# A change to a kernel

A Trainium2 kernel in Tile. Each change is traced through the code before it is run; then its result is given, and at the end why.

## The inputs

From the reference program:

~~~python
kernel_name = 'mk_gnn_ffn_d2_gnn_r8_8cd1f0'
~~~

The reference program's inputs, by name, type and shape:

~~~text
x: float32 [6250, 256]
src: int32 [206250]
dst: int32 [206250]
L0_gnn_W: float32 [256, 256]
L0_gnn_a_left: float32 [8, 32]
L0_gnn_a_right: float32 [8, 32]
L0_ffn_W_gat: float32 [256, 16]
L0_ffn_att_src: float32 [4, 4]
L0_ffn_att_dst: float32 [4, 4]
L0_ffn_b_gat: float32 [16]
L0_ffn_ln_gamma: float32 [16]
L0_ffn_ln_beta: float32 [16]
L0_ffn_W1: float32 [4, 256, 512]
L0_ffn_b1: float32 [4, 512]
L0_ffn_W2: float32 [4, 512, 256]
L0_ffn_b2: float32 [4, 256]
L0_ffn_edge_index: int32 [2, 131072]
L1_gnn_weight: float32 [4, 256, 64]
L1_gnn_att_src: float32 [1, 4, 64]
L1_gnn_att_dst: float32 [1, 4, 64]
L1_gnn_bias: float32 [256]
L1_ffn_router_w: float32 [8, 256]
L1_ffn_w1: float32 [8, 682, 256]
L1_ffn_w2: float32 [8, 256, 682]
L1_ffn_w3: float32 [8, 682, 256]
~~~

## The kernel

This version passes the check below. Parts that the changes do not touch are left out, as marked.

~~~python
import numpy as np
import concourse.bass as bass
import concourse.tile as tile
from concourse import mybir
from concourse.bass_isa import ReduceOp
from concourse.masks import make_identity
from concourse._compat import with_exitstack
F32 = mybir.dt.float32
F16 = mybir.dt.float16
BF = mybir.dt.bfloat16
I32 = mybir.dt.int32
F32R = mybir.dt.float32r
U8 = mybir.dt.uint8
AF = mybir.ActivationFunctionType
OP = mybir.AluOpType
AX = mybir.AxisListType
ENG = mybir.EngineType
PSUM = bass.MemoryType.PSUM
DRAM = bass.MemoryType.DRAM
P = 128
N = 6250
D = 256
NT = (N + P - 1) // P
# ... lines 24 to 29 left out
TMAX = 32
def rows_of(t):
    return P if t < NT - 1 else LAST
def advanced(steps):
    if hasattr(steps, "send"):
        try:
            next(steps)
# ... lines 37 to 39 left out
def finished(steps):
    while hasattr(steps, "send"):
        steps = advanced(steps)
    return steps
def staggered(works):
    active = []
    works = iter(works)
    more = True
    while more or active:
        for w in list(active):
            if next(w, "done") == "done":
                active.remove(w)
        w = next(works, None) if more else None
        if w is None:
            more = False
        elif next(w, "done") != "done":
            active.append(w)
class ChunkSort:
    def __init__(s, bd, tag, cols, tc_cols, cap):
        nc = bd.nc
        s.bd, s.tag, s.cols, s.tcc, s.cap = bd, tag, cols, tc_cols, cap
# ... lines 61 to 74 left out
    def prepare(s, key, row, pool, q):
# ... lines 76 to 80 left out
        while n0 < per:
# ... lines 82 to 88 left out
        for c0 in range(0, s.cols, step):
# ... lines 90 to 93 left out
            q.dma_start(ri[:, :n], row[:, c0:c0 + n])
# ... lines 95 to 110 left out
    def sort(s):
        for c in range(len(s.chunks)):
            yield from s.chunk(c)
        s.send()
    def send(s):
# ... lines 116 to 121 left out
        nc.scalar.copy(E, po[:2 * NT, :W])
# ... lines 123 to 141 left out
    def chunk(s, c):
        bd, nc = s.bd, s.bd.nc
# ... lines 144 to 157 left out
        C = bd.sort.tile([TMAX, 2, NT], F16, name="sc", bufs=2)[:n]
        nc.scalar.copy(C, pc[:n, None, :NT].to_broadcast([n, 2, NT]))
# ... lines 160 to 189 left out
        slot = bd.sort.tile([P, TMAX], F16, name="ss", bufs=2)[:, :n]
        nc.scalar.copy(slot, pn[:, :n])
# ... lines 192 to 210 left out
class Builder:
    def __init__(s, tc):
        s.tc, s.nc = tc, tc.nc
        s.tended, s.pace = [], 1
        s.held, s.may_hold = 0, 1
    def tend(s):
        for _ in range(s.pace):
            for f in list(s.tended):
                if next(f, "done") == "done":
                    s.tended.remove(f)
    def ps(s, tag, bufs=None):
# ... lines 222 to 240 left out
class Attention:
    def __init__(s, bd, tag, H, C, self_loop, T, K, keep, part=F32, until=None):
        s.bd, s.tag, s.H, s.C, s.self_loop, s.T, s.K = bd, tag, H, C, self_loop, T, K
        s.part, s.parts = part, {F32: 1, F32R: 2, BF: 3}[part]
        s.F = H * C
        s.R = s.F + 2 * H
        s.table = bd.dram.tile([NPAD, s.R], F32, name=f"table_{tag}")
# ... lines 248 to 253 left out
        bd, nc, F, H = s.bd, s.bd.nc, s.F, s.H
# ... lines 255 to 269 left out
    def project(s, b, xt, row):
        bd, nc, F, H, R = s.bd, s.bd.nc, s.F, s.H, s.R
        while bd.held >= bd.may_hold:
# ... lines 273 to 275 left out
        for k in range(2):
            nc.tensor.matmul(ph[:, :R + H], xt[:, k, :], s.w[:, k, :], start=(k == 0), stop=(k == 1))
        yield
        nc.scalar.copy(row, ph[:, :R])
        nc.vector.tensor_copy(s.elr[:, b, 0, :], ph[:, F:F + H])
        nc.vector.tensor_copy(s.elr[:, b, 1, :], ph[:, R:R + H])
        bd.held -= 1
    def shifts(s, pool):
        bd, nc, H = s.bd, s.bd.nc, s.H
# ... lines 285 to 319 left out
    def run(s, load_list, begin, finish, bg, quota, ready=None):
        bd, nc, H, F, R, K, C = s.bd, s.bd.nc, s.H, s.F, s.R, s.K, s.C
        pool = bd.att
        groups = []
        for b in range(NT):
            n = s.tiles(b) + (1 if s.self_loop else 0)
            for k0 in range(0, n, K):
                groups.append((b, k0, min(K, n - k0), k0 + K >= n))
# ... lines 328 to 330 left out
        def hook():
            bd.tend()
            owed[0] += quota
            while owed[0] >= 1.0:
                owed[0] -= 1.0
                if next(bg, "done") == "done":
                    break
        def gather(i):
            if i >= len(groups):
                return
            b, k0, kn, _ = groups[i]
            if b not in lists:
                lists[b] = load_list(b)
                lists.pop(b - 5, None)
            if k0 == 0 and b + 1 < NT and b + 1 not in lists:
                lists[b + 1] = load_list(b + 1)
            idx, _ = lists[b]
            g = pool.tile([P, K, R], F32, name="g", bufs=ahead)
# ... lines 349 to 356 left out
        def selectors(i):
            if not 0 <= i < len(groups):
                return
            b, k0, kn, _ = groups[i]
# ... lines 361 to 366 left out
        def turned(i):
# ... lines 368 to 372 left out
            for a in range(0, kn, per):
# ... lines 374 to 380 left out
                nc.scalar.copy(selt[:, a:a + m, :].rearrange("p k e -> p (k e)"), pt[:, :m * P])
            st[i]["selt"] = selt
        def targets(i):
            if not 0 <= i < len(groups):
                return
            b, _, kn, _ = groups[i]
            selt = st[i].pop("selt")
# ... lines 388 to 393 left out
        def terms(i):
            if not 0 <= i < len(groups):
                return
            kn, g, pe = groups[i][2], st[i]["g"], st[i].pop("pe")
            e2 = pool.tile([P, K, 2 * H], F32, name="e2", bufs=2)
            e = pool.tile([P, K, H], F32, name="e", bufs=2)
            nc.vector.tensor_tensor(e2[:, :kn], g[:, :kn, F:R],
# ... lines 401 to 404 left out
        def messages(i):
# ... lines 406 to 411 left out
            if s.parts == 2:
                first = pool.tile([P, K, F + H], s.part, name="part0", bufs=2)
                nc.scalar.copy(first[:, :kn], g[:, :kn, :F + H])
                st[i]["parts"] = [first]
        def split(i):
# ... lines 417 to 424 left out
            if s.parts == 2:
                p = pool.tile([P, K, F + H], s.part, name="part1", bufs=2)
                nc.vector.tensor_sub(p[:, :kn, :F + H], now, parts[0][:, :kn])
                parts.append(p)
            while len(parts) < s.parts:
# ... lines 430 to 435 left out
                parts.append(p)
        pa = [None]
        def sums(i):
# ... lines 439 to 449 left out
            st.pop(i)
            if last:
                bd.tended.append(finish(b, pa[0]))
# ... lines 453 to 477 left out
COLS_F = E_F // P
T_G = (35, 29)
T_F = (17, 15)
# ... lines 481 to 487 left out
def listed_kernel(ctx, tc, a, out, trouble):
    nc = tc.nc
    bd = Builder(tc)
    bd.trouble = trouble
    nc.vector.memset(trouble, 0.0)
    const = ctx.enter_context(tc.tile_pool(name="const", bufs=1))
    bd.dram = ctx.enter_context(tc.tile_pool(name="dram", bufs=1, space=DRAM))
    bd.psum = ctx.enter_context(tc.tile_pool(name="psum", bufs=1, space=PSUM))
    bd.ps_bufs = {"pa": 2, "pt": 2, "pe": 1}
    bd.ident = const.tile([P, P], F32, name="ident")
    make_identity(nc, bd.ident)
    bd.idents = {F32: bd.ident}
    for dt in (F32R, BF):
        bd.idents[dt] = const.tile([P, P], dt, name=f"ident_{dt}")
        nc.vector.tensor_copy(bd.idents[dt], bd.ident)
    bd.iota = const.tile([P, P], F32, name="iota")
    nc.gpsimd.iota(bd.iota, pattern=[[1, P]], base=0, channel_multiplier=0,
                   allow_small_or_imprecise_dtypes=True)
    bd.below = const.tile([P, P], F32, name="below")
    nc.gpsimd.iota(bd.below, pattern=[[1, P]], base=0, channel_multiplier=-1,
                   allow_small_or_imprecise_dtypes=True)
    nc.vector.tensor_scalar(bd.below, bd.below, 0.0, None, op0=OP.is_gt)
    bd.ones = const.tile([P, P], F32, name="ones")
# ... lines 511 to 514 left out
    before = const.tile([P, 8, 8], F32, name="before")
    nc.gpsimd.iota(before, pattern=[[1, 8], [-1, 8]], base=0, channel_multiplier=0,
                   allow_small_or_imprecise_dtypes=True)
    nc.vector.tensor_scalar(before, before, 0.0, None, op0=OP.is_gt)
    x_d = bd.dram.tile([NPAD, D], F32, name="x_d")
    def load_x(b0, nb, pool, name, bufs):
        t = pool.tile([P, nb, D], F32, name=name, bufs=bufs)
        nc.sync.dma_start(t, x_d[b0 * P:(b0 + nb) * P, :].rearrange("(t p) d -> p t d", p=P))
        return t
    def store_x(t, b0, nb):
        nc.sync.dma_start(x_d[b0 * P:(b0 + nb) * P, :].rearrange("(t p) d -> p t d", p=P), t)
    def rsqrt(r, var, t):
# ... lines 527 to 531 left out
        for _ in range(3):
# ... lines 533 to 538 left out
    def stats(x, pool, nb, bufs=3):
# ... lines 540 to 552 left out
        yield from rsqrt(r, var, t)
        return mv, r
    def normed(x, pool, name, bufs):
        mv, r = yield from stats(x[:, None, :], pool, 1)
        xh = pool.tile([P, D], F32, name=name, bufs=bufs)
        nc.vector.tensor_scalar(xh, x, mv[:, 0, 0:1], r[:, 0:1], op0=OP.subtract, op1=OP.mult)
        return xh
    def transposed(xh, dst, tag="w"):
        pt = bd.ps(tag)
        for c in range(2):
            nc.tensor.transpose(pt[:, c * P:(c + 1) * P], xh[:, c * P:(c + 1) * P], bd.ident)
        nc.scalar.copy(dst, pt[:, :2 * P].rearrange("p (c n) -> p c n", c=2))
# ... lines 565 to 582 left out
    small = ctx.enter_context(tc.tile_pool(name="small", bufs=1))
    with tc.tile_pool(name="mid", bufs=1) as mid:
        att1 = Attention(bd, "l1", 4, 64, False, T_G, 5, small, F32R, mid)
        xT = mid.tile([P, 2, NPAD], F32, name="xT")
        attf = Attention(bd, "f0", 4, 4, True, T_F, 9, mid, BF)
        with tc.tile_pool(name="lists", bufs=1) as bd.lists, tc.tile_pool(name="l0", bufs=1) as l0, \
                tc.tile_pool(name="psum_l0", bufs=1, space=PSUM) as bd.psum_w:
            bd.zero = l0.tile([P, 512], I32, name="zero")
            nc.vector.memset(bd.zero, 0)
            by_ffn = ChunkSort(bd, "ffn", COLS_F, TMAX, T_F[0] * P)
# ... lines 593 to 596 left out
            with tc.tile_pool(name="pro", bufs=1) as pro:
# ... lines 598 to 621 left out
                def find_starts():
# ... lines 623 to 639 left out
                    run = pro.tile([NT + 1, 1], F32, name="run")
                    nc.vector.tensor_scalar(run, ph[:NT + 1, 0:1], -1.0, 0.0, op0=OP.add, op1=OP.max)
                    run_i = pro.tile([NT + 1, 1], I32, name="run_i")
                    nc.vector.tensor_copy(run_i, run)
# ... lines 644 to 661 left out
                    nc.vector.scalar_tensor_tensor(start, run, float(SUB), cnt, op0=OP.mult, op1=OP.add)
# ... lines 663 to 682 left out
                def first(t):
                    t0, i = t // 7 * 7, t % 7
                    if i == 0:
                        rows[t0] = pro.tile([P, 7, att0.R], F32, name="rows", bufs=2)
# ... lines 687 to 691 left out
                    xh = pro.tile([P, D], F32, name="xh0", bufs=4)
                    nc.vector.tensor_scalar(xh, xg[t0][:, i, :], mv[:, i, 0:1], r[:, i:i + 1],
# ... lines 694 to 696 left out
                    if t0 + 7 < NT:
                        for _ in range(4):
# ... lines 699 to 702 left out
                    xt = pro.tile([P, 2, P], F32, name="xt0", bufs=4)
                    transposed(xh, xt, "pt")
                    yield
                    yield
                    yield from att0.project(t, xt, rows[t0][:, i, :])
# ... lines 708 to 711 left out
                attf.weights(a["f0_w_in"], a["f0_w_out"], a["f0_att"], pro, nc.scalar)
                att1.weights(a["l1_w_in"], a["l1_w_out"], a["l1_att"], pro, nc.scalar)
# ... lines 714 to 735 left out
            def sort_all():
                yield from by_ffn.prepare(a["ffn_dst"], a["ffn_src"], bd.sort, nc.sync)
                yield from by_ffn.sort()
                yield from by_src.prepare(a["gkey"], a["grow"], bd.sort, nc.sync)
                yield from by_src.sort()
            with tc.tile_pool(name="sort", bufs=1) as bd.sort, tc.tile_pool(name="att0", bufs=1) as bd.att:
# ... lines 742 to 744 left out
                def begin0(b):
                    x0[b] = load_x(b, 1, bd.att, "x0", 3)
                def finish0(b, pa):
                    xb = x0.pop(b)[:, 0, :]
# ... lines 749 to 756 left out
                    nc.vector.tensor_add(x1, x1, xb)
                    store_x(x1[:, None, :], b, 1)
                    yield
                    xh = yield from normed(x1, bd.att, "xh", 2)
                    yield
                    dst_t = xT[:, :, b * P:(b + 1) * P]
                    transposed(xh, dst_t)
                    yield
                    row = bd.att.tile([P, attf.R], F32, name="row", bufs=2)
                    yield from attf.project(b, dst_t, row)
                    nc.sync.dma_start(attf.table[b * P:(b + 1) * P, :], row)
                sorting = sort_all()
                att0.run(load_sorted, begin0, finish0, sorting, 0.96)
                finished(sorting)
                while bd.tended:
                    bd.tend()
                for cs, att in ((by_ffn, attf), (by_src, att1)):
                    note_any(bd.sort, cs.indicators(att.T[1] * P, bd.sort), f"lost_{cs.tag}")
        def load_list(cs, att, deep):
            T_most = att.T[0]
            def load(b):
                T = att.tiles(b)
                raw = bd.att.tile([P, 2, T_most], I32, name="raw", bufs=deep)
                nc.sync.dma_start(raw[:, :, :T], bass.AP(
                    tensor=cs.lst.tensor, offset=cs.lst.offset + b * cs.stride,
                    ap=[[T, P], [NT * cs.stride, 2], [1, T]]))
                hi = bd.att.tile([P, T_most], I32, name="hi", bufs=deep // 2)
                nc.vector.tensor_single_scalar(hi[:, :T], raw[:, 1, :T], 7, op=OP.bitwise_and)
                pl = bd.att.tile([P, T_most], I32, name="pl", bufs=deep // 2)
                nc.vector.tensor_single_scalar(pl[:, :T], raw[:, 1, :T], 3, op=OP.arith_shift_right)
                nc.vector.scalar_tensor_tensor(hi[:, :T], hi[:, :T], 1024.0, raw[:, 0, :T],
                                               op0=OP.mult, op1=OP.add)
                place = bd.att.tile([P, T_most + 1], F32, name="place", bufs=deep + 1)
                nc.vector.tensor_scalar(place[:, :T], pl[:, :T], -1.0, None, op0=OP.add)
                nc.vector.tensor_copy(place[:, T:T + 1], own)
                idx = bd.att.tile([P, T_most], I32, name="idx", bufs=deep + 1)
                nc.vector.tensor_scalar(idx[:, :T], hi[:, :T], -1.0, float(NO_ROW),
                                        op0=OP.mult, op1=OP.add)
                return idx, place
            return load
        def top_two(pool, s, nb, E, bufs=4):
            shape = [P, nb, E, E]
            cmp = pool.tile(shape, F32, name="cmp", bufs=bufs)
            eq = pool.tile(shape, F32, name="eq", bufs=bufs)
            above = pool.tile([P, nb, E], F32, name="above", bufs=4)
            other = s[:, :, None, :].to_broadcast(shape)
            self_ = s[:, :, :, None].to_broadcast(shape)
            nc.vector.tensor_tensor(eq, other, self_, op=OP.is_equal)
            nc.vector.tensor_tensor(cmp, other, self_, op=OP.is_gt)
            yield
            nc.vector.tensor_tensor(eq, eq, before[:, None, :E, :E].to_broadcast(shape), op=OP.mult)
            yield
            nc.vector.tensor_add(cmp, cmp, eq)
            yield
            nc.vector.tensor_reduce(above, cmp, axis=AX.X, op=OP.add)
            yield
            return above
        def exp_from_top(pool, s, nb, E):
            m = pool.tile([P, nb], F32, name="smax", bufs=4)
            nc.vector.tensor_reduce(m, s, axis=AX.X, op=OP.max)
            yield
            ex = pool.tile([P, nb, E], F32, name="ex", bufs=4)
            nc.vector.tensor_sub(ex, s, m[:, :, None].to_broadcast([P, nb, E]))
            nc.scalar.activation(ex, ex, AF.Exp)
            yield
            return ex
        def over_sum(pool, v, nb, E, plus):
            s = pool.tile([P, nb], F32, name="esum", bufs=4)
            nc.vector.tensor_reduce(s, v, axis=AX.X, op=OP.add)
            yield
            if plus:
                nc.vector.tensor_scalar(s, s, plus, None, op0=OP.add)
                yield
            nc.vector.reciprocal(s, s)
            yield
            nc.vector.tensor_tensor(v, v, s[:, :, None].to_broadcast([P, nb, E]), op=OP.mult)
            yield
        E0, FF0 = 4, 512
        with tc.tile_pool(name="f0", bufs=1) as f0, tc.tile_pool(name="attf", bufs=1) as bd.att, \
                tc.tile_pool(name="psum_f0", bufs=1, space=PSUM) as bd.psum_w:
            bd.ps_bufs.update(w=3)
            bd.ahead = 5
            w1 = [f0.tile([P, E0, 2, FF0], F32R, name=f"w1_{j}") for j in range(2)]
            w2 = [f0.tile([P, E0, 4, D], F32R, name=f"w2_{j}") for j in range(2)]
            b1 = f0.tile([P, E0, 4], F32, name="b1")
            b2 = f0.tile([E0, D], F32, name="b2")
            nc.scalar.dma_start(b1, a["f0_b1"])
            nc.scalar.dma_start(b2, a["f0_b2"])
            b_gat = everywhere(f0, a["f0_b_gat"], "b_gat")
            gamma = everywhere(f0, a["f0_gamma"], "gamma")
            beta = everywhere(f0, a["f0_beta"], "beta")
            sizes = [2] * ((NT - 1) // 2) + [1]
            def expert_weights():
# ... lines 850 to 863 stand in the diff
                nc.vector.tensor_scalar(div, pa[:, 16:20], 1e-30, None, op0=OP.max)
                yield
                nc.vector.reciprocal(div, div)
                yield
                if i == 0:
                    agg[b] = f0.tile([P, nb, 16], F32, name="agg", bufs=4)
                ag = agg[b - i]
                nc.vector.tensor_tensor(ag[:, i, :].rearrange("p (h c) -> p h c", h=4),
                                        pa[:, :16].rearrange("p (h c) -> p h c", h=4),
                                        div[:, :, None].to_broadcast([P, 4, 4]), op=OP.mult)
# ... lines 874 to 880 stand in the diff
                nc.vector.tensor_tensor(ag, ag, every(b_gat), op=OP.add)
                yield
                mu = f0.tile([P, nb], F32, name="mu", bufs=4)
                nc.vector.tensor_reduce(mu, ag, axis=AX.X, op=OP.add)
                yield
                nc.vector.tensor_scalar(mu, mu, 1.0 / 16, None, op0=OP.mult)
                yield
                nc.vector.tensor_sub(ag, ag, mu[:, :, None].to_broadcast(shape))
                yield
                sq = f0.tile(shape, F32, name="sq", bufs=4)
                nc.vector.tensor_mul(sq, ag, ag)
                yield
                va = f0.tile([P, nb], F32, name="va", bufs=4)
                nc.vector.tensor_reduce(va, sq, axis=AX.X, op=OP.add)
                yield
                nc.vector.tensor_scalar(va, va, 1.0 / 16, LN_EPS, op0=OP.mult, op1=OP.add)
                yield
                r = f0.tile([P, nb], F32, name="r16", bufs=4)
                yield from rsqrt(r, va, f0.tile([P, nb], F32, name="t16", bufs=4))
                nc.vector.tensor_tensor(ag, ag, r[:, :, None].to_broadcast(shape), op=OP.mult)
                yield
                nc.vector.tensor_tensor(ag, ag, every(gamma), op=OP.mult)
                yield
                nc.vector.tensor_tensor(ag, ag, every(beta), op=OP.add)
                yield
                sco = f0.tile([P, nb, E0], F32, name="sco", bufs=4)
                nc.vector.tensor_reduce(sco, ag.rearrange("p t (h c) -> p t c h", h=4),
                                        axis=AX.X, op=OP.add)
                yield
                nc.vector.tensor_scalar(sco, sco, 0.25, None, op0=OP.mult)
                yield
                above = yield from top_two(f0, sco, nb, E0)
                gates = yield from exp_from_top(f0, sco, nb, E0)
                nc.vector.scalar_tensor_tensor(gates, above, 2.0, gates, op0=OP.is_lt, op1=OP.mult)
# ... lines 915 to 924 stand in the diff
                        for c in range(4):
                            for q, (j, k) in enumerate(PAIRS):
                                nc.tensor.matmul(py[:, :D], hT[j][:, c, i * P:(i + 1) * P],
                                                 w2[k][:, e, c, :], start=(c == 0 and q == 0),
# ... lines 929 to 942 stand in the diff
                        ph = bd.ps("w")
                        for k in range(2):
                            for q, (i, j) in enumerate(PAIRS):
                                nc.tensor.matmul(ph[:, :n], w1[i][:, e, k, c * P:(c + 1) * P],
                                                 xp[j][:, k, :n], start=(k == 0 and q == 0),
                                                 stop=(k == 1 and q == 2))
                        h = f0.tile([P, 2 * P], F32, name="h", bufs=3)
                        nc.scalar.activation(h[:, :n], ph[:, :n], AF.Gelu, bias=b1[:, e, c:c + 1])
                        if before_it is not None:
                            two_parts(*before_it)
                        before_it = (hT[0][:, c, :n], hT[1][:, c, :n], h[:, :n])
                        yield
                        if late is not None:
                            next(late, None)
                            yield
                    if late is not None:
                        for _ in late:
# ... lines 960 to 1007 stand in the diff
        bd.ps_bufs.update(w=3)
        bd.ahead = 5
        w13 = [f1.tile([P, E1, 2, FF1], F32, name=f"w{j}") for j in (1, 3)]
        router = f1.tile([P, 2, E1], F32, name="router")
        nc.scalar.dma_start(router, a["f1_router"].rearrange("(k p) e -> p k e", p=P))
        bias = everywhere(f1, a["l1_bias"], "bias")
        full = FF1 // P
        for e in range(E1):
            for w, g in zip(w13, (a["f1_w1"], a["f1_w3"])):
                nc.scalar.dma_start(w[:, e], g[e].rearrange("(k p) f -> p k f", p=P))
        stray = f1.tile([P, D + 2], F32, name="row0", bufs=1)
        nc.vector.memset(stray, 0.0)
        nc.gpsimd.iota(stray[:, D + 1:].bitcast(I32), pattern=[[0, 1]], base=NPAD,
                       channel_multiplier=1)
        for e in range(E1):
            nc.scalar.dma_start(queue[e * CAP:e * CAP + P, :], stray)
        nc.scalar.dma_start(out[NPAD:, :], stray[:, :D])
        seen = f1.tile([P, E1], F32, name="seen")
        nc.vector.memset(seen, 0.0)
        base = f1.tile([P, E1], F32, name="base")
        nc.gpsimd.iota(base, pattern=[[CAP, E1]], base=P, channel_multiplier=0,
                       allow_small_or_imprecise_dtypes=True)
        lost = f1.tile([P, 2], F32, name="lost")
        nc.gpsimd.iota(lost, pattern=[[P, 2]], base=E1 * CAP, channel_multiplier=1,
                       allow_small_or_imprecise_dtypes=True)
        valid = f1.tile([P, 1], F32, name="valid")
        nc.vector.tensor_scalar(valid, own, float(LAST), None, op0=OP.is_lt)
        todo = f1.tile([P, 3, P], F32, name="todo")
        nc.vector.memset(todo, 0.0)
        todo_i = f1.tile([1, 2, P], I32, name="todo_i")
        tiles_done = f1.tile([E1, 1], F32, name="tiles_done")
        nc.vector.memset(tiles_done, 0.0)
        own_e = own[:E1]
        own_base = f1.tile([E1, 1], F32, name="own_base")
        nc.vector.tensor_scalar(own_base, own_e, float(CAP), None, op0=OP.mult)
        x2 = {}
        def begin1(b):
            x2[b] = load_x(b, 1, bd.att, "x2", 1)
        ready_tiles = [0]
        def finish1(b, pa):
            r = rows_of(b)
            xb = x2.pop(b)[:, 0, :]
            nc.vector.tensor_add(xb, xb, bias)
            div = f1.tile([P, 4], F32, name="div", bufs=2)
            nc.vector.tensor_scalar(div, pa[:, 256:260], 1e-30, None, op0=OP.max)
            nc.vector.reciprocal(div, div)
            x3 = f1.tile([P, D], F32, name="x3", bufs=1)
            nc.vector.tensor_tensor(x3.rearrange("p (h c) -> p h c", h=4),
                                    pa[:, :256].rearrange("p (h c) -> p h c", h=4),
                                    div[:, :, None].to_broadcast([P, 4, 64]), op=OP.mult)
            nc.vector.tensor_add(x3, x3, xb)
            nc.sync.dma_start(out[b * P:b * P + r, :], x3[:r])
            yield
            mv, rs = yield from stats(x3[:, None, :], f1, 1)
            rows = [f1.tile([P, D + 2], F32, name=f"row{i}", bufs=1) for i in range(2)]
            for row in rows:
                nc.vector.tensor_scalar(row[:, :D], x3, mv[:, 0, 0:1], rs[:, 0:1],
                                        op0=OP.subtract, op1=OP.mult)
                nc.gpsimd.iota(row[:, D + 1:].bitcast(I32), pattern=[[0, 1]], base=b * P,
                               channel_multiplier=1)
            yield
            xt = f1.tile([P, 2, P], F32, name="xt", bufs=1)
            transposed(rows[0], xt)
            yield
            yield
            pl = bd.ps("w")
            for k in range(2):
                nc.tensor.matmul(pl[:, :E1], xt[:, k, :], router[:, k, :], start=(k == 0),
                                 stop=(k == 1))
            yield
            lg = f1.tile([P, 1, E1], F32, name="lg", bufs=2)
            nc.vector.tensor_copy(lg[:, 0, :], pl[:, :E1])
            yield
            probs = yield from exp_from_top(f1, lg, 1, E1)
            yield from over_sum(f1, probs, 1, E1, 0.0)
            above = yield from top_two(f1, probs, 1, E1, 1)
            nc.vector.scalar_tensor_tensor(probs, above, 2.0, probs, op0=OP.is_lt, op1=OP.mult)
            yield
            yield from over_sum(f1, probs, 1, E1, 1e-9)
            pick = f1.tile([P, 2, E1], F32, name="pick", bufs=2)
# ... lines 1088 to 1112 left out
            at = f1.tile([P, 2], F32, name="at", bufs=2)
# ... lines 1114 to 1183 left out
        tiles = {}
        def fetch(j):
            row = nc.values_load(todo_i[0:1, 1, j:j + 1], engines=[ENG.SP], min_val=0,
# ... lines 1187 to 1189 left out
            nc.sync.dma_start(xr, queue[bass.ds(row, P), :])
            e = nc.values_load(todo_i[0:1, 0, j:j + 1], engines=[ENG.SP], min_val=0, max_val=E1 - 1,
                               skip_runtime_bounds_check_because="it counts experts")
# ... lines 1193 to 1206 left out
        def first_products(j, h, e):
# ... lines 1208 to 1210 left out
            for w in w13:
# ... lines 1212 to 1215 left out
                ps.append(p)
# ... lines 1217 to 1221 left out
        def turn_hidden(j, h):
# ... lines 1223 to 1227 left out
            s = t.pop(h)
# ... lines 1229 to 1233 left out
            nc.scalar.copy(t["hT"][:, 3 * h:3 * h + whole, :].rearrange("p c n -> p (c n)"),
                           pt[:, :whole * P])
            if whole < n:
                nc.scalar.copy(t["hT"][:q, 3 * h + whole, :], pt[:q, whole * P:n * P])
        def second_products(j):
            t = tiles[j]
            py = bd.ps("w")
            for c in range(NC1):
                q = min(P, FF1 - c * P)
                nc.tensor.matmul(py[:, :D], t["hT"][:q, c, :], t["w2"][:q, c, :],
# ... lines 1244 to 1247 left out
            nc.scalar.activation(y, py[:, :D], AF.Copy, scale=t["g"][:, 0:1])
            t["y"] = y
            to_add.append(j)
        to_add = []
        def add():
            if to_add:
                j = to_add.pop(0)
                t = tiles.pop(j)
# ... lines 1256 to 1259 left out
        def expert_of(j):
            return nc.values_load(todo_i[0:1, 0, j:j + 1], engines=[ENG.PE], min_val=0,
                                  max_val=E1 - 1,
                                  skip_runtime_bounds_check_because="it counts experts")
        def all_tiles():
            e_of = {}
            fetched = 0
            for j in range(TILES + 1):
                if j < TILES:
                    while ready_tiles[0] <= j:
# ... lines 1270 to 1277 left out
                    yield from first_products(j, 0, e_of[j])
# ... lines 1279 to 1282 left out
                if j < TILES:
                    yield from first_products(j, 1, e_of[j])
                    yield
                if j:
                    yield from second_products(j - 1)
# ... lines 1288 to 1292 left out
            while to_add:
                add()
        bd.pace = 2
        work = all_tiles()
        def shifted1():
            with tc.tile_pool(name="shf1", bufs=1) as sh:
                att1.shifts(sh)
        att1.run(load_list(by_src, att1, 3), begin1, finish1, work, 1.0, shifted1)
        going = True
        while going or bd.tended:
            bd.tend()
            going = next(work, "done") != "done"
K = 4
# ... lines 1306 to 1312 left out
def any_edges_kernel(ctx, tc, a, out):
# ... lines 1314 to 1327 left out
    before = const.tile([P, 8, 8], F32, name="before")
    nc.gpsimd.iota(before, pattern=[[1, 8], [-1, 8]], base=0, channel_multiplier=0,
                   allow_small_or_imprecise_dtypes=True)
    nc.vector.tensor_scalar(before, before, 0.0, None, op0=OP.is_gt)
# ... lines 1332 to 1337 left out
    def sort_edges(tag, key, other, pn, pool, psum):
# ... lines 1339 to 1359 left out
        nc.vector.tensor_scalar(blk, oi, float(NT), None, op0=OP.min)
# ... lines 1361 to 1391 left out
        at = pool.tile([NT, cap], F32, name="at")
        nc.gpsimd.iota(at, pattern=[[1, cap]], base=0, channel_multiplier=0,
                       allow_small_or_imprecise_dtypes=True)
        nc.vector.tensor_scalar(at, at, first, None, op0=OP.is_ge)
# ... lines 1396 to 1410 left out
        for j in range(cols):
# ... lines 1412 to 1424 left out
            sent.append(s.ins)
# ... lines 1426 to 1445 left out
    def normed_t(pool, psum, mv, rstd, t, dst):
        xh = pool.tile([P, D], F32, name="xh", bufs=3)
        nc.vector.tensor_scalar(xh, x[:, t, :], mv[:, t, 0:1], rstd[:, t:t + 1],
                                op0=OP.subtract, op1=OP.mult)
        pt = psum.tile([P, 2, P], F32, name="pt", bufs=2)
        for c in range(2):
            nc.tensor.transpose(pt[:, c, :], xh[:, c * P:(c + 1) * P], ident)
        nc.scalar.copy(dst, pt)
    def gather_group(pool, table, R, idx):
        g = pool.tile([P, K, R], F32, name="g", bufs=4)
# ... lines 1456 to 1465 left out
    def attention(tag, H, C, w_in, w_out, att, edges, self_loop, xt_of, pool):
        F = H * C
        R = F + H
        acc = pool.tile([P, NT, R], F32, name="acc")
        es = pool.tile([P, NT, 2 * H], F32, name="es")
        top = pool.tile([P, NT, H], F32, name="top")
        table = dram.tile([NPAD, R], F32, name=f"g_table_{tag}")
        with tc.tile_pool(name=f"g_proj_{tag}", bufs=1) as wp, \
                tc.tile_pool(name=f"g_proj_ps_{tag}", bufs=2, space=PSUM) as pp:
            w = wp.tile([P, 2, R + H], F32, name="w")
# ... lines 1476 to 1488 left out
            for t in range(NT):
                xt = xt_of(t, wp, pp)
                ph = pp.tile([P, R + H], F32, name="ph")
                for k in range(2):
                    nc.tensor.matmul(ph, xt[:, k, :], w[:, k, :], start=(k == 0), stop=(k == 1))
                nc.scalar.copy(acc[:, t, :], ph[:, :R])
                nc.vector.tensor_copy(es[:, t, :H], ph[:, R:])
# ... lines 1496 to 1499 left out
            el = acc[:, :, F:R]
# ... lines 1501 to 1503 left out
            by_head = acc[:, :NT - 1, F:R].rearrange("p t h -> p h t")
            nc.vector.tensor_reduce(ext[:, :H], by_head, axis=AX.X, op=OP.max)
            nc.vector.tensor_reduce(lo, by_head, axis=AX.X, op=OP.min)
            nc.vector.tensor_max(ext[:LAST, :H], ext[:LAST, :H], acc[:LAST, NT - 1, F:R])
            nc.vector.tensor_tensor(lo[:LAST], lo[:LAST], acc[:LAST, NT - 1, F:R], op=OP.min)
# ... lines 1509 to 1537 left out
        with tc.tile_pool(name=f"g_wide_{tag}", bufs=2) as lp, \
                tc.tile_pool(name=f"g_wide_ps_{tag}", bufs=2, space=PSUM) as pp:
            with tc.For_i(0, n_wide, 1) as g0:
# ... lines 1541 to 1546 left out
                g, s = gather_group(lp, table, R, idx)
                up = lp.tile([P, K, H], F32, name="up")
                nc.vector.tensor_tensor(up, g[:, :, F:R], base[:, None, :].to_broadcast([P, K, H]),
# ... lines 1550 to 1563 left out
        with tc.tile_pool(name=f"g_self_{tag}", bufs=1) as sp:
# ... lines 1565 to 1573 left out
            if self_loop:
# ... lines 1575 to 1578 left out
                nc.scalar.activation(acc[:, :, F:R], tmp, AF.Exp)
                for t in range(NT):
                    msg = acc[:, t, :F].rearrange("p (h c) -> p h c", h=H)
                    nc.vector.tensor_tensor(
                        msg, msg, acc[:, t, F:R, None].to_broadcast([P, H, C]), op=OP.mult)
            else:
                nc.vector.memset(acc_f, 0.0)
        with tc.tile_pool(name=f"g_loop_{tag}", bufs=2) as lp, \
                tc.tile_pool(name=f"g_loop_ps_{tag}", bufs=2, space=PSUM) as pp:
            with tc.For_i(0, n_groups, U) as g0:
# ... lines 1589 to 1593 left out
                _, blocks = nc.values_load_multi_w_load_instructions(
# ... lines 1595 to 1597 left out
                for u in range(U):
                    b = blocks[u]
                    g, s = gather_group(lp, table, R, idxs[:, u])
# ... lines 1601 to 1604 left out
                    nc.scalar.copy(st, pt)
# ... lines 1606 to 1611 left out
                    nc.vector.tensor_add(e, g[:, :, F:R], pe[:, :, :H])
                    nc.vector.scalar_tensor_tensor(e, e, 0.2, e, op0=OP.mult, op1=OP.max)
                    nc.vector.tensor_sub(e, e, pe[:, :, H:])
                    nc.scalar.activation(g[:, :, F:R], e, AF.Exp)
                    msg = g[:, :, :F].rearrange("p k (h c) -> p k h c", h=H)
                    nc.vector.tensor_tensor(
                        msg, msg, g[:, :, F:R][:, :, :, None].to_broadcast([P, K, H, C]),
                        op=OP.mult)
                    pa = pp.tile([P, R], F32, name="pa")
# ... lines 1621 to 1623 left out
                    sums = acc_f[:, bass.ds(b * R, R)]
                    nc.vector.tensor_add(sums, sums, pa)
        div = top
        nc.vector.tensor_scalar(div, acc[:, :, F:R], 1e-30, None, op0=OP.max)
        nc.vector.reciprocal(div, div)
        return acc, div
    def add_attention(tag, H, C, acc, div, bias):
        for t in range(NT):
# ... lines 1632 to 1634 left out
            r = rows_of(t)
# ... lines 1636 to 1643 left out
    def transient_xt(mv, rstd):
        def xt_of(t, pool, psum):
            xt = pool.tile([P, 2, P], F32, name="xt", bufs=3)
            normed_t(pool, psum, mv, rstd, t, xt)
            return xt
# ... lines 1649 to 1666 left out
        ex = pool.tile([P, NT, E], F32, name="ex")
# ... lines 1668 to 1678 left out
    with tc.tile_pool(name="g_l0", bufs=1) as lp0:
        with tc.tile_pool(name="g_sort0", bufs=1) as sp, \
                tc.tile_pool(name="g_sort0_ps", bufs=1, space=PSUM) as sps:
            by_dst = sort_edges("dst", a["dst"], a["src"], 125, sp, sps)
            by_ffn = sort_edges("ffn", a["ffn_dst"], a["ffn_src"], 128, sp, sps)
# ... lines 1684 to 1687 left out
    E0, FF0 = 4, 512
    with tc.tile_pool(name="g_f0", bufs=1) as fp0, tc.tile_pool(name="g_f0t", bufs=1) as tp0:
        mv, rstd = norm_stats(fp0)
        xT = tp0.tile([P, 2, NPAD], F32, name="xT")
        gates = fp0.tile([P, NT, E0], F32, name="gates")
# ... lines 1693 to 1696 left out
        with tc.tile_pool(name="g_g0", bufs=1) as gp:
            acc, div = attention("f0", 4, 4, a["f0_w_in"], a["f0_w_out"], a["f0_att"], by_ffn, True,
# ... lines 1699 to 1722 left out
            sco = gp.tile([P, NT, E0], F32, name="sco")
# ... lines 1724 to 1726 left out
            sel = top_two(gp, sco, E0)
            ex = exp_from_top(gp, sco, E0)
            nc.vector.tensor_mul(gates, ex, sel)
            over_sum(gp, gates, E0, 0.0)
        with tc.tile_pool(name="g_sort1", bufs=1) as sp, \
                tc.tile_pool(name="g_sort1_ps", bufs=1, space=PSUM) as sps, \
                tc.tile_pool(name="g_ex0", bufs=2) as ep, \
                tc.tile_pool(name="g_ex0_ps", bufs=3, space=PSUM) as pp:
            b1 = ep.tile([P, E0, 4], F32, name="b1", bufs=1)
            nc.sync.dma_start(b1, a["f0_b1"])
            for e in range(E0):
                w1 = ep.tile([P, 2, FF0], F32, name="w1")
# ... lines 1739 to 1743 left out
                for n0, n in n_blocks:
# ... lines 1745 to 1752 left out
                    for i in range(n // P):
                        t = n0 // P + i
                        py = pp.tile([P, D], F32, name="py")
                        for c in range(4):
                            nc.tensor.matmul(py, hT[:, c, i * P:(i + 1) * P], w2[:, c, :],
                                             start=(c == 0), stop=False)
                        nc.tensor.matmul(py, ones[0:1, :], b2, start=False, stop=True)
                        r = rows_of(t)
                        nc.vector.scalar_tensor_tensor(
                            x[:r, t, :], py[:r], gates[:r, t, e:e + 1], x[:r, t, :],
# ... lines 1763 to 1765 left out
    with tc.tile_pool(name="g_l1", bufs=1) as lp1:
# ... lines 1767 to 1775 left out
    with tc.tile_pool(name="g_f1", bufs=1) as fp1:
        xT = fp1.tile([P, 2, NPAD], F32, name="xT1")
        gates = fp1.tile([P, NT, E1], F32, name="gates1")
        with tc.tile_pool(name="g_r1", bufs=1) as rp, \
                tc.tile_pool(name="g_r1_ps", bufs=2, space=PSUM) as pp:
# ... lines 1781 to 1783 left out
            for t in range(NT):
                xt = xT[:, :, t * P:(t + 1) * P]
                normed_t(rp, pp, mv, rstd, t, xt)
                pl = pp.tile([P, E1], F32, name="pl")
                for k in range(2):
                    nc.tensor.matmul(pl, xt[:, k, :], rw[:, k, :], start=(k == 0), stop=(k == 1))
                nc.vector.tensor_copy(gates[:, t, :], pl)
            probs = exp_from_top(rp, gates, E1)
            over_sum(rp, probs, E1, 0.0)
            sel = top_two(rp, probs, E1)
            nc.vector.tensor_mul(gates, probs, sel)
            over_sum(rp, gates, E1, 1e-9)
        with tc.tile_pool(name="g_ex1", bufs=2) as ep, \
                tc.tile_pool(name="g_ex1_ps", bufs=2, space=PSUM) as pp:
            for e in range(E1):
# ... lines 1799 to 1806 left out
                for n0, n in n_blocks:
# ... lines 1808 to 1819 left out
                    for i in range(n // P):
                        t = n0 // P + i
                        py = pp.tile([P, D], F32, name="py")
                        for c in range(NC1):
                            q = wid[c]
                            nc.tensor.matmul(py, hT[:q, c, i * P:(i + 1) * P], w2[:q, c, :],
                                             start=(c == 0), stop=(c == NC1 - 1))
                        r = rows_of(t)
                        nc.vector.scalar_tensor_tensor(
                            x[:r, t, :], py[:r], gates[:r, t, e:e + 1], x[:r, t, :],
# ... lines 1830 to 1838 left out
def gnn_ffn_kernel(tc, a, out):
    nc = tc.nc
    with tc.tile_pool(name="flags", bufs=1) as flags:
# ... lines 1842 to 1901 left out
def kernel(**inputs):
    from concourse.bass_utils import run_bass_kernel_spmd
# ... lines 1904 to 1906 left out
~~~

## The check

Each version is built for the chip and then run in the instruction-level simulator with its race detector on. The run must end, and the outputs must be finite and agree with the reference within bounds. A version can fail by a data race, a semaphore race, a deadlock, NaN or inf, wrong values, a read of memory that it has not written, or a refusal by the build. The simulator fills memory that was never written with NaN and refuses most reads of bytes that still belong to an earlier tile. Tile gives a tile its slot at its first write; tiles of one tag take their slots in the order in which the code first writes them, while other ready work may be reordered; a deadlock over slots is found when the kernel is built.

## Change 1, to the kernel above

~~~diff
--- before.py
+++ after.py
@@ -850,14 +850,13 @@
                 for e in range(E0):
                     for w, given in ((w1, a["f0_W1"][e].rearrange("(k p) f -> p k f", p=P)),
                                      (w2, a["f0_W2"][e].rearrange("(c p) d -> p c d", p=P))):
-                        t = f0.tile([P, 2 * FF0], F32, name="wt", bufs=1)
+                        t = f0.tile([P, 2 * FF0 * 2], F32, name="y", bufs=LEAD + 1)[:, :2 * FF0]
                         t = t.rearrange("p (k f) -> p k f", k=given.shape[1])
                         nc.sync.dma_start(t, given)
                         for _ in range(8):
                             yield
                         two_parts(w[0][:, e], w[1][:, e], t)
-            works = [expert_weights()]
-            agg = {}
+            agg, ys = {}, {}
             def finishf(b, pa):
                 i, nb = b % 2, (2 if b < NT - 1 else 1)
                 div = f0.tile([P, 4], F32, name="div", bufs=3)
@@ -874,7 +873,7 @@
                 if i == nb - 1:
                     agg.pop(b - i)
                     gates = yield from gating(ag, nb)
-                    works.append(experts(b - i, nb, gates))
+                    yield from combined(b - i, nb, gates)
             def gating(ag, nb):
                 shape = [P, nb, 16]
                 every = lambda v: v[:, None, :].to_broadcast(shape)
@@ -915,10 +914,10 @@
                 yield
                 yield from over_sum(f0, gates, nb, E0, 0.0)
                 return gates
-            def experts(b0, nb, gates):
-                xb = load_x(b0, nb, f0, "xb", 3) if nb == 2 else load_x(b0, nb, f0, "xb1", 1)
+            def experts(b0, nb):
                 n = nb * P
-                r = rows_of(b0)
+                y = f0.tile([P, 2 * E0 * D], F32, name="y", bufs=LEAD + 1)
+                y = y.rearrange("p (t e d) -> p t e d", t=2, e=E0)
                 def second(e, hT):
                     for i in range(nb):
                         py = bd.ps("w")
@@ -929,14 +928,11 @@
                                                  stop=(c == 3 and q == 2))
                             if c % 2:
                                 yield
-                        nc.vector.scalar_tensor_tensor(
-                            xb[:r, i, :], py[:r, :D], gates[:r, i, e:e + 1], xb[:r, i, :],
-                            op0=OP.mult, op1=OP.add)
+                        nc.scalar.copy(y[:, i, e, :], py[:, :D])
                 late, before_it = None, None
-                xp = [f0.tile([P, 2, 2 * P], F32R, name=f"xp{j}", bufs=2) for j in range(2)]
+                xp = [f0.tile([P, 2, 2 * P], F32R, name=f"xp{j}", bufs=1) for j in range(2)]
                 two_parts(xp[0][:, :, :n], xp[1][:, :, :n], xT[:, :, b0 * P:b0 * P + n])
-                for _ in range(5):
-                    yield
+                yield
                 for e in range(E0):
                     hT = [f0.tile([P, 4, 2 * P], F32R, name=f"hT{j}", bufs=2) for j in range(2)]
                     for c in range(4):
@@ -960,48 +956,57 @@
                             pass
                     late = second(e, hT)
                 two_parts(*before_it)
+                for _ in late:
+                    yield
+                ys[b0] = y
+            def combined(b0, nb, gates):
+                while b0 not in ys:
+                    next(ffn)
+                y = ys.pop(b0)
+                xb = load_x(b0, nb, f0, "xb", 2)
+                r = rows_of(b0)
                 for i in range(nb):
                     pg = bd.ps("w")
                     nc.tensor.transpose(pg[:E0, :P], gates[:, i, :], bd.ident)
                     gT = f0.tile([E0, P], F32, name="gT", bufs=2)
                     nc.scalar.copy(gT, pg[:E0, :P])
-                    next(late, None)
                     yield
                     pb = bd.ps("w")
                     nc.tensor.matmul(pb[:, :D], gT, b2, start=True, stop=True)
                     nc.vector.tensor_add(xb[:r, i, :], xb[:r, i, :], pb[:r, :D])
                     yield
-                for _ in late:
-                    yield
+                    for e in range(E0):
+                        nc.vector.scalar_tensor_tensor(
+                            xb[:r, i, :], y[:r, i, e, :], gates[:r, i, e:e + 1], xb[:r, i, :],
+                            op0=OP.mult, op1=OP.add)
+                        yield
                 store_x(xb, b0, nb)
                 for i in range(nb):
                     bd.tended.append(onward(b0 + i, xb[:, i, :]))
             def onward(b, x2):
-                xh = yield from normed(x2, f0, "xh", 3)
-                yield
-                xt = f0.tile([P, 2, P], F32, name="xt", bufs=3)
+                xh = yield from normed(x2, f0, "xh", 2)
+                yield
+                xt = f0.tile([P, 2, P], F32, name="xt", bufs=2)
                 transposed(xh, xt)
                 yield
                 yield
-                row = f0.tile([P, att1.R], F32, name="row", bufs=3)
+                row = f0.tile([P, att1.R], F32, name="row", bufs=2)
                 yield from att1.project(b, xt, row)
                 nc.sync.dma_start(att1.table[b * P:(b + 1) * P, :], row)
-            busy = [False]
-            def in_turn():
+            def all_experts():
+                yield from expert_weights()
+                for b in range(0, NT, 2):
+                    yield from experts(b, min(2, NT - b))
                 while True:
-                    busy[0] = bool(works)
-                    if works:
-                        yield from works.pop(0)
-                    else:
-                        yield
-            turn = in_turn()
+                    yield
+            LEAD = 1
+            ffn = all_experts()
             bd.pace = 2
             def shifted():
                 with tc.tile_pool(name="shf", bufs=1) as sh:
                     attf.shifts(sh)
-            attf.run(load_list(by_ffn, attf, 5), lambda b: None, finishf, turn, 2.6, shifted)
-            while works or busy[0] or bd.tended:
-                next(turn)
+            attf.run(load_list(by_ffn, attf, 3), lambda b: None, finishf, ffn, 2.2, shifted)
+            while bd.tended:
                 bd.tend()
     with tc.tile_pool(name="f1", bufs=1) as f1, tc.tile_pool(name="att1", bufs=1) as bd.att, \
             tc.tile_pool(name="psum_f1", bufs=1, space=PSUM) as bd.psum_w:
~~~

### Trace

1. Hunks in order.
   - Weight staging: tag `wt` (1 slot, 4 KiB) becomes tag `y` (`LEAD + 1` = 2 slots, 8 KiB each), sliced to 1024 columns. `works` goes and `ys` comes.
   - `finishf`: enters `combined` instead of queueing `experts`.
   - `experts`: loses gates and `xb`, and gains a `y` tile of 2·4·256 = 2048 F32.
   - `second`: evacuates `py` by `nc.scalar.copy` into `y`. `xp` drops to one slot.
   - `combined`: new. It pulls `ffn`, loads `xb` (2 slots), adds bias and the four gated terms, and stores.
   - `onward`: `xh`, `xt` and `row` drop from 3 slots to 2.
   - `in_turn` becomes `all_experts`. Quota goes from 2.6 to 2.2, list depth from 5 to 3, and the tail loop only tends.

2. Names. `LEAD` and `ffn` are assigned before `attf.run`, and none of the generator bodies that use them starts before it. `ys` exists from the first hunk. Can `next(ffn)` re-enter a running generator? `combined` runs under `bd.tend()`, which `hook` calls before `next(bg, "done")`. No printed line inside `experts` calls `tend`, so no re-entry appears.

3. Shapes. The staging slice holds 1024 columns: k=2 gives f=512 for W1, and k=4 gives 256 for W2. Both match `given`. `y` as (t=2, e=4, d=256) is 2048. On the last trip b=48, `nb` = min(2, 1) = 1, so `y[:, 1]` is never written. `combined` loops over `range(nb)` and reads `[:r, 0]` only, so no unwritten byte is read.

4. Operands. `nc.scalar.copy(y[:, i, e, :], py[:, :D])` reads PSUM and writes SBUF in F32, which ScalarE may do. The DVE `scalar_tensor_tensor` now takes `y` and `xb` from SBUF with a [P,1] gate. All start at partition 0, so the two-quadrant hazard does not arise.

5. Values. The old form accumulated gate·py onto `xb` per expert, then gT·b2. The new form adds the bias first and then the same four terms, so only the rounding order differs. `load_x` in `combined` reads `x_d` stored by `finish0`, and Tile tracks that dependence.

6. Space. Added: 16 KiB. Released: `wt` 4, `xp` 4, `xb` 2, `xb1` 1, `xh` 1, `xt` 1, `row` about 1, lists under 1. Growth is about 1 to 2 KiB, and the total cannot be formed from the printed lines.

7. Lists at depth 3. `place` and `idx` have 4 slots, `hi` and `pl` one. Could the load for b+4 block something that block b's selectors need? Selectors of b need the earlier `place(b)` and their own tags, not a later list. A blocked load only delays a later gather. No cycle is visible.

8. `xb` with two slots. The last reader of `xb` for pair k is `xh` in `onward`, queued as `combined` ends and needing no later `xb`. The load for the pair after next may wait, but the earlier reads do not depend on it.

9. `y` slots. Pair numbers are k = 0, 1, 2, and so on. With two slots, y(k+2) is first written only after the last read of y(k), which is in `combined(k)`. What holds `ffn` back from emitting y(k+2) earlier? `all_experts` runs `for b in range(0, NT, 2): yield from experts(...)` and never tests `len(ys)` or `LEAD`. `while b0 not in ys: next(ffn)` only pulls it forward. Only the quota of 2.2 per hook bounds the lead.

10. If y(k+2) is emitted early, does that merely stall? Its `py` comes from `bd.ps("w")`, with 3 slots. The copy out of the first `py` waits for the `y` slot, so that PSUM slot stays taken. The second `py` (i=1) stays taken likewise, and then the third (e=1, i=0). `combined(k)` needs `pg = bd.ps("w")` and `pb = bd.ps("w")`, first written after those in code order. With all three held, `pg` never gets a slot, `xb` never gets its bias, y(k) is never read, and the slot never frees. That is a cycle, and reordering of ready work does not break it.

11. Steps per `experts` at nb=2: 1 at the start, 4 for e=0, 8 each for e=1..3, then 4 for the last `late`, which is 33. `expert_weights` yields 4·2·8 = 64. The whole is about 64 + 25·33, near 885.

12. Hooks. `T_F` = (17, 15) with a self loop gives 18 or 16 tiles per block, and K=9 makes two groups either way. That is 98 groups, four per pair. The number of `hook()` calls per group is in the lines left out of `run`. With three, a pair earns 12·2.2 = 26.4 steps, under 33. `ffn` then lags, `combined` pulls it, and no cycle forms. With four, a pair earns 35.2 steps, over 33, and the lead grows by about 2 steps per pair.

13. Four per group, first trip. Pair 0 needs 4 groups, some lag of `sums`, and about 38 gating yields at pace 2 (19 hooks), so `combined(0)` starts near hook 50. `ffn` has then made about 112 steps, 48 past the weights, so y(0) is done and pair 1 is half way. `combined` takes about 12 tends, 6 hooks, 13 more steps, which puts `ffn` at 61 when y(0) is last read. The first write of y(2) is near step 66+11, so the first trip is safe.

14. Middle trip. A gain of 2.2 steps per pair over 12 pairs is 26 steps, so the lead at the last read of y(12) is near 87. That is past the first two blocked `py` and close to the third. By the last pairs it exceeds 100, with three held. So under four hooks the cycle of step 10 closes in the later half; with more hooks it closes sooner.

15. Which count is likelier? At four, 392·2.2 = 862 against 885 steps. The old quota gave 392·2.6 = 1019 against roughly 39·25+64 = 1039. Both balance at four, which suggests that count without proving it.

16. Weighing. Values, operands and unwritten reads close on printed lines. The fault met first, if any, is the slot cycle between tag `y` and PSUM tag `w`, since no line limits how far `all_experts` runs ahead. It hinges on the unseen hook count, and the balance of quotas leans towards it. The forecast is a deadlock found at build, with a pass quite possible if the hooks are fewer.

Verdict before the run: it deadlocks (chance of passing: 45 in 100).

### Result

The version deadlocked.

~~~text
DeadlockException: Deadlock detected!
Tile xb_56322 (needed by I-56323, InstDMACopy from kernel.py::522) is waiting for a slot of tag 'xb' (without tag= or offset=, a tile's tag is its name) of pool 'f0' (bufs=2); all of that tag's slots are held by xb_54447, xb_55385.
Tile xp0_55150 (needed by I-55152, InstTensorCopy from kernel.py::566) is waiting for a slot of tag 'xp0' (without tag= or offset=, a tile's tag is its name) of pool 'f0' (bufs=1); all of that tag's slots are held by xp0_54272.
Tile y_54271 (needed by I-54583, InstTensorCopy from kernel.py::931) is waiting for a slot of tag 'y' (without tag= or offset=, a tile's tag is its name) of pool 'f0' (bufs=2); all of that tag's slots are held by y_52516, y_53397.
Tile ps_w_54686 (needed by I-54687, InstMatmult from kernel.py::975) is waiting for a slot of tag 'ps_w' (without tag= or offset=, a tile's tag is its name) of pool 'psum_f0' (bufs=3); all of that tag's slots are held by ps_w_54459, ps_w_54584, ps_w_54660.
Tile ex_58076 (needed by I-58077, InstTensorTensor from kernel.py::819) is waiting for a slot of tag 'ex' (without tag= or offset=, a tile's tag is its name) of pool 'f0' (bufs=4); all of that tag's slots are held by ex_54315, ex_55257, ex_56201, ex_57139.
Tile sco_60290 (needed by I-60291, InstTensorReduce from kernel.py::906) is waiting for a slot of tag 'sco' (without tag= or offset=, a tile's tag is its name) of pool 'f0' (bufs=4); all of that tag's slots are held by sco_57857, sco_58799, sco_59685, sco_60194.
If the tiles on a line above must be live at the same time, raise bufs= for their tag or give some of them another tag.
  line 1909, in kernel: nc, given = build(arrays_of({k: np.asarray(i) for k, i in inputs.items()}))
  line 1904, in build: with tile.TileContext(nc) as tc:
~~~

## Trying a fix

Steps 9 and 10 found it. y_54271 waits at line 931 with both y slots held; ps_w_54686, the pb matmul of `combined` (line 975), finds all three ps_w slots taken. `all_experts` must hold its next `y` until an older one's reads are issued.

~~~diff
--- before.py
+++ after.py
@@ -962,6 +962,7 @@
             def combined(b0, nb, gates):
                 while b0 not in ys:
-                    next(ffn)
-                y = ys.pop(b0)
+                    if next(ffn):
+                        yield
+                y = ys[b0]
                 xb = load_x(b0, nb, f0, "xb", 2)
                 r = rows_of(b0)
@@ -981,4 +982,5 @@
                             op0=OP.mult, op1=OP.add)
                         yield
+                ys.pop(b0)
                 store_x(xb, b0, nb)
                 for i in range(nb):
@@ -997,4 +999,6 @@
                 yield from expert_weights()
                 for b in range(0, NT, 2):
+                    while len(ys) > LEAD:
+                        yield True
                     yield from experts(b, min(2, NT - b))
                 while True:
~~~

An entry now stays in `ys` until its last gated term is issued, so at most two `y` tiles are outstanding, and each reuse follows the old reads and their `pg` and `pb` in code order. The true value yielded when full lets a waiting `combined` return to `tend`, so no Python loop spins. Space is unchanged. The remaining risk is a second shortage among the tags cut to two slots, such as `xb`, or in the shorter lists. Chance of passing: 83 in 100.

The patched version passed the check.

The pass confirms that bounding the lead cures the fault for the check. "each reuse follows the old reads and their `pg` and `pb`" is false for the first two pairs: their slots last held weight staging. Given up is overlap in code order: pair k+2's early hidden products are emitted only after the last gated term of pair k. A wait ahead of the first `py` would be looser. No hunk ran alone, nor the patched version on a chip.

## Why change 1 failed

A producer may lead its consumer by as many tiles as the tag has slots. A write that needs one more slot waits for the consumer's reads, and while it waits it must not hold the slots of another tag that those reads need, where the consumer's tile is first written later in code order. That tiles of one tag are first written in code order is the check's own statement. Before the change, `works` received a pair only after its gates, `in_turn` ran the pairs one after another, and `py` was added straight into `xb`. After it, the copy of `py` into `y` waits for reads in `combined`, and the `pb` that those reads need waits for a PSUM slot that such a `py` keeps.

On a chip. The build stops while the instructions are being ordered, so no program exists and nothing reaches a chip.

The trace in hindsight. The forecast was right, and steps 9 and 10 decided it: nothing bounds how far `all_experts` leads. Step 10 is false about `pg`. "`pg` never gets a slot": the waiting tile belongs to the `pb` matmul, one step later. The messages do not name the third holder, ps_w_54660; step 10's `py` (e=1, i=0) fits it, since its copy also waits for `y`. Step 13's "112 steps" is 110 (50·2.2), so 46 past the weights, and its 61 becomes 59; the first trip stays safe. Step 14's 87 then becomes 85, and its "close to the third" is false: that `py` begins at step 66+15 = 81, so such a lead is already past it. Step 5 misorders the old sums: there the bias was added before the last expert's term, since `late` of e=3 reached its `scalar_tensor_tensor` only in the final `for _ in late:`; its conclusion on rounding stands. Steps 14 and 15 rest on a guessed hook count, as `run` is partly left out. The result settles that a third pair's `y` is asked for while two are still held, but not at which pair.

To carry over. When a producer generator is split from its consumer and hands over tiles of a limited tag, look for a line that bounds the lead. Then check whether a blocked producer keeps slots of a second tag that the consumer needs.
